# A change to a kernel

A Trainium2 kernel in raw Bass. Each change is traced through the code before it is run; then its result is given, and at the end why.

## The inputs

From the reference program:

~~~python
kernel_name = 'mk_seq_postln_d1_jaxref_r4_87d275'
~~~

The reference program's inputs, by name, type and shape:

~~~text
L0_attn_u: float32 [2, 2048, 512]
L0_attn_W_in: float32 [2184, 512]
L0_attn_conv_w: float32 [1152, 4]
L0_attn_conv_b: float32 [1152]
L0_attn_dt_bias: float32 [8]
L0_attn_A_log: float32 [8]
L0_attn_D: float32 [8]
L0_attn_norm_w: float32 [1024]
L0_attn_W_out: float32 [512, 1024]
L0_ffn_W_up: float32 [2048, 512]
L0_ffn_W_gate: float32 [2048, 512]
L0_ffn_W_down: float32 [512, 2048]
~~~

## The kernel

This version passes the check below. Parts that the changes do not touch are left out, as marked.

~~~python
class Waits:
    def __init__(self, eng):
        self.eng, self.had = eng, {}
    def wait_ge(self, sem, v):
        if v > self.had.get(id(sem), 0):
            self.had[id(sem)] = v
            self.eng.wait_ge(sem, v)
def build_program(nc, uT, un, win, wdt_d, wout, wffn, par, out):
    import concourse.mybir as mybir
    from contextlib import ExitStack
    F32, F32R, BF16 = mybir.dt.float32, mybir.dt.float32r, mybir.dt.bfloat16
    ALU, AF, AX = mybir.AluOpType, mybir.ActivationFunctionType, mybir.AxisListType.X
    mult, add, sub = ALU.mult, ALU.add, ALU.subtract
    ctx = ExitStack()
    NG, NCH = 16, 32
    base = 16512
    top = [0]
    def sb(name, shape, dt=F32, offset=None):
        size = 2 if dt == BF16 else 4
        for s in shape[1:]:
            size *= s
        size = (size + 31) // 32 * 32
        if offset is None:
            offset = top[0]
            top[0] += size
        return nc.alloc_sbuf_tensor_at("s_" + name, shape, dt, offset=base + offset), offset
    NJ = 17
    whi, o_whi = sb("whi", [128, NJ, 4, 128], F32R)
    wlo, o_wlo = sb("wlo", [128, NJ, 4, 128], F32R)
    wlr, _ = sb("wlr", [128, NJ, 4, 128], F32, o_wlo)
    wohi, _ = sb("wohi", [128, 8, 512], F32R)
    wolo, o_wolo = sb("wolo", [128, 8, 512], F32R)
# ... lines 33 to 49 stand in the diff
    hf, _ = sb("hf", [128, 2, 512], F32, o_bcx + 4096)
    xT, o_xT = sb("xT", [128, 3, 8, 128])
    hh, _ = sb("hh", [128, 3, 512], F32R, o_xT)
    hl, _ = sb("hl", [128, 3, 512], F32R, o_xT + 6144)
# ... lines 54 to 57 left out
    ygl, _ = sb("ygl", [128, 8, 128], F32R, o_yg)
    ygh, _ = sb("ygh", [128, 8, 128], F32R)
    x1n[1] = sb("x1n1", [128, 4, 512], F32, o_yg)[0]
    zs, _ = sb("zs", [128, 8, 256])
    st, _ = sb("st", [128, 4, 128])
    cx, _ = sb("cx", [128, 2, 4, 128])
    cd, _ = sb("cd", [128, 2, 256])
    gm, _ = sb("gm", [128, 4, 128])
    btr, _ = sb("btr", [128, 4, 64])
    rr, _ = sb("rr", [128, 3, 512])
# ... lines 68 to 74 stand in the diff
    sc16, _ = sb("sc16", [128, 8, 16])
    dtv, _ = sb("dtv", [128, 2, 16])
    cum, _ = sb("cum", [128, 2, 16])
    ddt, _ = sb("ddt", [128, 2, 16])
# ... lines 79 to 85 stand in the diff
    wsc, _ = sb("wsc", [128, 16])
    wdr, _ = sb("wdr", [128, 4, 32])
    assert base + top[0] <= nc.sbuf_usable_end, top[0]
    ident, tri, ones = pm[:, 0:128], pm[:, 128:256], pm[:, 256:384]
    convw = pm[:, 384:420].rearrange("p (j k) -> p j k", k=4)
    convb, normw, p24 = pm[:, 420:429], pm[:, 429:437], pm[:, 437:461]
    ps = [ctx.enter_context(nc.psum_tensor("ps%d" % i, [128, 512], F32)) for i in range(8)]
    IPB, MISC = ps[0:3], ps[3]
    B0, B2, B3 = ps[4:6], ps[6], ps[7]
    UB, GB, DB = (ps[0], ps[2]), (ps[1], ps[3]), ps[4:8]
    x1d = nc.dram_tensor("x1_scratch", [4096, 512], F32, kind="Internal").ap()
    ctd = nc.dram_tensor("ct_scratch", [16, 16, 128], F32, kind="Internal").ap()
    def sem(name):
        return ctx.enter_context(nc.semaphore(name))
    def sems(name, n):
        return [sem("%s%d" % (name, i)) for i in range(n)]
    d_w, d_wo = sems("d_w", 17), sems("d_wo", 8)
    d_wdt, d_par, d_u, d_ct, d_ws = sem("d_wdt"), sem("d_par"), sem("d_u"), sem("d_ct"), sem("d_ws")
    d_bc, d_r, d_x1, d_xn = sems("d_bc", 2), sems("d_r", 3), sems("d_x1", 3), sems("d_xn", 2)
    d_o = [sems("d_o%d" % i, 4) for i in range(2)]
    s_whi, s_wlo, s_wlop = sem("whi"), sem("wlo_dve"), sem("wlo_pool")
# ... lines 107 to 113 stand in the diff
    s_cte, s_cum, s_G, s_GM = sem("cte"), sem("cum"), sem("G"), sem("GM")
    s_TR, s_xTe, s_gate = sems("TR", 2), sems("xTe", 2), sems("gate", 2)
    s_seg, s_E, s_expbc, s_M, s_Cexp, s_DI = sem("seg"), sem("E"), sem("expbc"), sem("M"), sem("Cexp"), sem("DI")
    s_dd, s_dec, s_wz, s_xw, s_Y, s_Sd = sem("dd"), sem("dec"), sem("wz"), sem("xw"), sem("Y"), sem("Sd")
    s_ST, s_S, s_ygh, s_sq, s_ygl, s_sqsum = sem("ST"), sem("S"), sem("ygh"), sem("sq"), sem("ygl"), sem("sqsum")
    s_SQ, s_ms, s_rs, s_OP, s_r1, s_ln = sem("SQ"), sem("ms"), sem("rs"), sem("OP"), sem("r1"), sem("ln_step")
    s_ve, s_rs1, s_x1 = sem("ve"), sem("rs1"), sem("x1")
    s_wabs, s_wtot, s_WT, s_scl, s_thr = sem("wabs"), sem("wtot"), sem("WT"), sem("scl"), sem("thr")
    s_lt, s_tern = sem("lt"), sem("tern")
    s_T1, s_x1h, s_x1l = sem("T1"), sem("x1h"), sem("x1l")
    s_up, s_gt, s_sil, s_h, s_hh, s_hl = sem("up"), sem("gt"), sem("sil"), sem("h"), sem("hh"), sem("hl")
    s_down, s_D, s_r2 = sem("down"), sem("D"), sem("r2")
    s_ln2c, s_ve2, s_rs2, s_ln2 = sem("ln2_step"), sem("ve2"), sem("rs2"), sem("ln2")
# ... lines 127 to 141 left out
    def program_pe(e):
# ... lines 143 to 147 left out
        def DT(n):
# ... lines 149 to 154 left out
            for k in range(4):
                i = e.matmul(MISC[32 * k:32 * k + 32, 0:256], wdr[:, k, :], uraw[:, k, :], start=True, stop=True)
            i.then_inc(s_DT, 1)
        def dtT(n):
            w.wait_ge(d_par, 16)
            w.wait_ge(s_dte, n + 1)
            for c in range(2):
                i = e.transpose(MISC[:, 128 * c:128 * c + 128], dts[:, 128 * c:128 * c + 128], ident)
            i.then_inc(s_dtT, 1)
        def ip(n, k):
# ... lines 165 to 171 stand in the diff
                else:
                    w.wait_ge(s_wlop, POOL_LO.index(j) + 1)
                m = 0
                for kk in range(4):
                    for wt, u in ((whi, uhi), (whi, ulo), (wlo, uhi)):
                        o = e.matmul(IPB[r % 3][:, 256 * i:256 * i + 256], wt[:, j, kk, :], u[:, kk, :],
                                     start=(m == 0), stop=(m == 11))
                        m += 1
            o.then_inc(s_ip, 1)
        def CUM(n):
            DA = sc16[:, 7, :]
            w.wait_ge(s_dA, n + 1)
            e.matmul(MISC[:, 0:16], tri, DA, start=True, stop=True)
            e.matmul(MISC[0:16, 32:160], DA, tri, start=True, stop=True).then_inc(s_CUM, 1)
        def G(n):
            w.wait_ge(s_silc, 5 * n + 1)
            w.wait_ge(s_cum, n + 1)
            for c in range(2):
                s = slice(128 * c, 128 * c + 128)
                e.matmul(MISC[:, s], bt[0:64, s], cd[0:64, n % 2, s], start=True, stop=True)
            for c in range(2):
                s = slice(128 * c, 128 * c + 128)
                i = e.transpose(MISC[:, 256 + 64 * c:320 + 64 * c], bt[0:64, s], ident[0:64, 0:64])
            i.then_inc(s_G, 1)
        def TR(c, half):
            n = c // 2
            w.wait_ge(s_silc, 5 * n + 5)
            if c % 2:
                w.wait_ge(s_xTe[half], c)
            elif c:
                w.wait_ge(s_gate[half], c)
            for i in range(4):
                o = e.transpose(B0[half][:, 128 * i:128 * i + 128],
                                xact[:, 4 * half + i, 128 * (c % 2):128 * (c % 2) + 128], ident)
            o.then_inc(s_TR[half], 1)
        def Y(c):
            w.wait_ge(s_DI, c + 1)
            later = c + 1 if c % 2 else c + 2
            for half in range(2):
                w.wait_ge(s_xTe[half], later)
                if c % 2:
                    w.wait_ge(s_gate[half], c)
# ... lines 214 to 234 left out
        def SQ(c):
            w.wait_ge(s_sqsum, c + 1)
            w.wait_ge(s_cst, 1)
            if c == NCH - 1:
                w.wait_ge(s_S, c)
                dst = B3[:, 0:1]
            else:
# ... lines 242 to 247 left out
                dst = MISC[:, 0:1]
            e.matmul(dst, sqs[:], cst[:, 1:2], start=True, stop=True).then_inc(s_SQ, 1)
# ... lines 250 to 261 left out
        def WT():
            w.wait_ge(s_wtot, 1)
            w.wait_ge(s_ms, NCH - 2)
            e.matmul(MISC[:, 0:3], ones, wsc[:, 0:3], start=True, stop=True).then_inc(s_WT, 1)
        def T1(g, k):
            bank = (UB, GB)[k % 2][k // 2]
# ... lines 268 to 278 stand in the diff
                w.wait_ge(s_sil, 16 * (g - 1) + (9 if k == 0 else 11))
            else:
                w.wait_ge(s_h, 16 * (g - 1) + (9 if k == 1 else 11))
            for c in range(4):
                o = e.transpose(bank[:, 128 * c:128 * c + 128], x1n[g % 2][:, c, 128 * k:128 * k + 128], ident)
            o.then_inc(s_T1, 1)
        def free_bank(g, j, mi):
# ... lines 286 to 288 left out
            elif j == 11:
                w.wait_ge(s_x1l, 4 * (g + 1) + (1 if mi == 0 else 2) if g < 7 else 32)
                w.wait_ge((s_sil, s_h)[mi], E - 1)
            elif j == 13:
                w.wait_ge(s_x1l, 4 * (g + 1) + (3 if mi == 0 else 4) if g < 7 else 32)
                w.wait_ge((s_sil, s_h)[mi], E - 1)
            elif j in (10, 12):
# ... lines 296 to 298 left out
        def expert(g, j, mi):
            bank = (UB, GB)[mi][parity(j)]
# ... lines 301 to 305 left out
            for k in range(4):
                for x in (x1h, x1l):
                    o = e.matmul(bank[:], tern[:, j, 512 * mi + 128 * k:512 * mi + 128 * k + 128], x[g % 2][:, k, :],
# ... lines 309 to 311 left out
        def down(g, j):
# ... lines 313 to 316 left out
            for c in range(4):
                if j == 0:
                    if g:
                        w.wait_ge(s_r2, 4 * (g - 1) + c + 1)
                    elif c < 2:
                        w.wait_ge(s_gate[c], NCH)
                    elif c == 2:
# ... lines 324 to 342 left out
        DT(0); ip(0, 0); dtT(0); ip(0, 1); ip(0, 2); ip(0, 3); CUM(0); ip(0, 4); G(0)
        ip(0, 5); ip(0, 6); ip(0, 7); ip(0, 8)
        DT(1); dtT(1); TR(0, 0); TR(0, 1); ip(1, 0); ip(1, 1); TR(1, 1); TR(1, 0); CUM(1); ip(1, 2); ip(1, 3)
        ip(1, 4); Y(0); G(1); ST(0); ip(1, 5); Y(1); OP(0); ip(1, 6); SQ(0); ST(1); ip(1, 7); SQ(1)
        TR(2, 1); TR(2, 0); ip(1, 8); TR(3, 0); TR(3, 1)
        for n in range(2, NG):
            c = 2 * n - 2
            DT(n); OP(c - 1); dtT(n); ip(n, 0); ip(n, 1); ip(n, 2); Y(c); CUM(n); ip(n, 3); ip(n, 4); G(n)
            ST(c); ip(n, 5); OP(c); Y(c + 1); ip(n, 6); SQ(c); ST(c + 1); ip(n, 7); SQ(c + 1)
            TR(c + 2, 1); TR(c + 2, 0); ip(n, 8); TR(c + 3, 0); TR(c + 3, 1)
# ... lines 353 to 363 left out
        for g in range(8):
            for j in range(16):
# ... lines 366 to 370 left out
                elif g:
# ... lines 372 to 375 left out
    def program_act(e):
        w = Waits(e)
        def split_in(j):
            w.wait_ge(d_w[j], 16)
            e.activation(whi[:, j, :, :], wlr[:, j, :, :], AF.Copy).then_inc(s_whi, 1)
        def split_out(k):
            w.wait_ge(d_par, 16)
            w.wait_ge(d_wo[k], 16)
            e.activation(wohi[:, k, :], wolr[:, k, :], AF.Copy, scale=normw[:, k:k + 1]).then_inc(s_wohi, 1)
        def expA():
            w.wait_ge(d_par, 16)
            e.activation(negA[:, 0:8], p24[:, 0:8], AF.Exp)
            e.activation(negA[:, 8:16], p24[:, 0:8], AF.Exp).then_inc(s_expA, 1)
        def f_uhi(n):
            w.wait_ge(d_u, 16 * (n + 1))
            w.wait_ge(s_ip, 9 * n)
            e.activation(uhi[:], uraw[:], AF.Copy).then_inc(s_uhi, 1)
        def f_zs(n, q):
            k = 5 + q
            w.wait_ge(s_ip, 9 * n + k + 1)
# ... lines 396 to 427 stand in the diff
        def f_xTe(c, half):
            w.wait_ge(s_TR[half], c + 1)
            if c >= 3:
                w.wait_ge(s_Y, c - 2)
                w.wait_ge(s_xw, c - 2)
            e.activation(xT[:, c % 3, 4 * half:4 * half + 4, :].rearrange("p h s -> p (h s)"),
                         B0[half][:], AF.Copy).then_inc(s_xTe[half], 1)
        def f_seg(c):
            n, odd, m2 = c // 2, c % 2, c % 2
            w.wait_ge(d_bc[m2], bc_n(c))
            w.wait_ge(s_cum, n + 1)
            if c >= 2:
                w.wait_ge(s_Y, c - 1)
                w.wait_ge(s_sqsum, c - 1)
            for h in range(8):
                o = e.activation(mm[:, m2, h, :], bcx[:, m2, h, :], AF.Relu,
                                 bias=cum[:, n % 2, 8 * odd + h:8 * odd + h + 1], scale=-1.0)
            o.then_inc(s_seg, 1)
        def f_E(c):
            m2 = c % 2
            w.wait_ge(s_seg, c + 1)
            e.activation(mm[:, m2, :, :], mm[:, m2, :, :], AF.Exp, scale=-1.0).then_inc(s_E, 1)
# ... lines 450 to 467 left out
        def f_ygh(c):
            w.wait_ge(s_gate[0], c + 1)
            w.wait_ge(s_gate[1], c + 1)
            e.activation(ygh[:], ygr[:], AF.Copy).then_inc(s_ygh, 1)
        def f_sq(c):
            w.wait_ge(s_gate[0], c + 1)
            w.wait_ge(s_gate[1], c + 1)
            e.activation(mm[:, c % 2, :, :], ygr[:], AF.Square).then_inc(s_sq, 1)
        def wabs(i):
            if i >= 48:
                return
            w.wait_ge(d_ws, 16 * (i + 1))
            e.activation(wst[:], wst[:], AF.Abs, accum_out=wsum[:, i:i + 1]).then_inc(s_wabs, 1)
        def f_x1h(g, k):
            bank = (UB, GB)[k % 2][k // 2]
            w.wait_ge(s_T1, 4 * g + (k + 1 if g else (2, 1, 3, 4)[k]))
# ... lines 484 to 490 stand in the diff
                w.wait_ge(s_ST, NCH - 1)
            else:
                w.wait_ge(s_gt, 16 * (g - 1))
            e.activation(x1h[g % 2][:, k, :], bank[:], AF.Copy).then_inc(s_x1h, 1)
        def f_sil(g, j):
# ... lines 496 to 502 left out
            e.activation(sil[:, E % 2, :], UB[parity(j)][:], AF.Silu, scale=wsc[:, 4:5]).then_inc(s_sil, 1)
        def f_hh(g, j):
# ... lines 505 to 513 left out
            e.activation(hh[:, E % 3, :], hf[:, E % 2, :], AF.Copy).then_inc(s_hh, 1)
        f_uhi(0); split_in(16); split_in(8); expA(); split_in(9); split_in(10); f_xe(0, 0); split_in(12)
        split_in(11); f_spexp(0); split_in(13); split_in(14); f_xe(0, 1); split_in(15); split_in(1); split_in(0)
        f_xe(0, 2); split_in(2); split_in(3); split_in(4); f_silc(0, 0); wabs(0); split_in(7); split_in(6)
        split_out(2); f_silc(0, 1); f_xe(0, 3); f_xe(0, 4); split_out(0); split_in(5); f_zs(0, 0)
        f_seg(0); f_silc(0, 2); f_zs(0, 1); f_silc(0, 3); split_out(4); split_out(6); wabs(1)
        f_zs(0, 2); f_uhi(1); f_silc(0, 4); f_zs(0, 3); f_spexp(1); f_E(0); f_xTe(0, 0); f_xTe(0, 1); f_xe(1, 0)
        split_out(3); f_xe(1, 1); f_dec(0); f_xTe(1, 0); f_dec(1); f_seg(1); f_xe(1, 2)
        split_out(1); split_out(5); f_xTe(1, 1); f_E(1); f_silc(1, 0); f_ygh(0); f_sq(0); wabs(2)
        split_out(7); f_silc(1, 1); f_xe(1, 3); f_silc(1, 2); f_xe(1, 4); f_seg(2); f_silc(1, 3); f_sq(1)
        wabs(3); f_ygh(1); f_zs(1, 0); f_silc(1, 4); f_zs(1, 1); f_zs(1, 2); f_xTe(2, 0); f_xTe(2, 1); f_seg(3)
        for n in range(2, NG):
            c = 2 * n - 2
            f_zs(n - 1, 3); f_xTe(c + 1, 1); f_uhi(n); f_E(c); f_E(c + 1); f_xe(n, 0); f_spexp(n); f_dec(c)
# ... lines 528 to 536 stand in the diff
        c = NCH - 2
        f_zs(NG - 1, 3); f_xTe(c + 1, 1); f_E(c + 1); f_xTe(c + 1, 0); f_sq(c); f_x1h(0, 0); f_ygh(c)
        f_x1h(0, 1); f_x1h(0, 3); f_x1h(0, 2); f_sil(0, 0); f_sq(c + 1); f_sil(0, 1); f_ygh(c + 1)
        f_hh(0, 0); f_hh(0, 1); f_sil(0, 2); f_sil(0, 3); f_hh(0, 2); f_hh(0, 3)
# ... lines 541 to 547 left out
    def program_dve(e):
        w = Waits(e)
        taps_done = [0]
        sp_done = [0]
        def split_in(j):
            w.wait_ge(s_whi, WHI_ORDER.index(j) + 1)
            e.tensor_tensor(wlo[:, j, :, :], wlr[:, j, :, :], whi[:, j, :, :].bitcast(F32), sub).then_inc(s_wlo, 1)
        def split_out(k):
# ... lines 556 to 566 stand in the diff
                o = e.tensor_scalar(di[:, h, :], ident, p24[:, 8 + h:9 + h], None, mult)
            o.then_inc(s_di, 1)
        def f_ulo(n):
            w.wait_ge(s_uhi, n + 1)
# ... lines 571 to 590 stand in the diff
        def f_dte(n):
# ... lines 592 to 611 stand in the diff
            e.scalar_tensor_tensor(NEG, NEG, 2.0, X, mult, sub).then_inc(s_neg, 1)
        def f_dA(n):
            X, NEG, EE, RC, SS, QQ, PP, DA = (sc16[:, i, :] for i in range(8))
            g = n % 2
            w.wait_ge(s_spexp, n + 1)
            sp(e.tensor_scalar(RC, EE, 2.0, None, add))
            w.wait_ge(s_sp, sp_done[0])
            sp(e.reciprocal(RC, RC))
            w.wait_ge(s_sp, sp_done[0])
            sp(e.tensor_tensor(SS, EE, RC, mult))
            w.wait_ge(s_sp, sp_done[0])
            sp(e.tensor_tensor(QQ, SS, SS, mult))
            w.wait_ge(s_sp, sp_done[0])
            sp(e.tensor_scalar(PP, QQ, 1.0 / 15, None, mult))
            for d in (13, 11, 9, 7, 5, 3):
                w.wait_ge(s_sp, sp_done[0])
                sp(e.scalar_tensor_tensor(PP, PP, 1.0 / d, QQ, add, mult))
            w.wait_ge(s_sp, sp_done[0])
            e.scalar_tensor_tensor(PP, PP, 1.0, SS, add, mult)
            sp(e.tensor_scalar(X, X, 0.0, None, ALU.max))
            if n >= 2:
                w.wait_ge(s_M, 2 * n - 2)
                w.wait_ge(s_wz, 2 * n - 2)
            w.wait_ge(s_sp, sp_done[0])
            sp(e.scalar_tensor_tensor(dtv[:, g, :], PP, 2.0, X, mult, add))
            w.wait_ge(s_sp, sp_done[0])
            e.tensor_tensor(DA, dtv[:, g, :], negA[:], mult).then_inc(s_dA, 1)
        def f_cte(n):
            w.wait_ge(s_CUM, n + 1)
            w.wait_ge(d_ct, 16 * n)
            w.wait_ge(s_dtT, n + 1)
            e.tensor_copy(cts[:], MISC[0:16, 32:160]).then_inc(s_cte, 1)
            if n >= 2:
                w.wait_ge(s_seg, 2 * n - 2)
                w.wait_ge(s_dd, 2 * n - 2)
            e.tensor_copy(cum[:, n % 2, :], MISC[:, 0:16]).then_inc(s_cum, 1)
        def f_GM(n):
            q0 = (2 * n) % 4
            w.wait_ge(s_G, n + 1)
            if n >= 2:
                w.wait_ge(s_M, 2 * n - 2)
                w.wait_ge(s_ST, 2 * n - 2)
            e.tensor_tensor(gm[:, q0:q0 + 2, :], MISC[:, 0:256].rearrange("p (c s) -> p c s", c=2),
                            tri.unsqueeze(1).to_broadcast([128, 2, 128]), mult)
            e.tensor_copy(btr[:, q0:q0 + 2, :],
                          MISC[:, 256:384].rearrange("p (c n) -> p c n", c=2)).then_inc(s_GM, 1)
        def f_M(c):
            n, odd, m2 = c // 2, c % 2, c % 2
            w.wait_ge(s_E, c + 1)
            w.wait_ge(s_GM, n + 1)
            w.wait_ge(s_dA, n + 1)
            w.wait_ge(s_sp, sp_done[0])
            for h in range(8):
                o = e.scalar_tensor_tensor(mm[:, m2, h, :], mm[:, m2, h, :],
                                           dtv[:, n % 2, 8 * odd + h:8 * odd + h + 1], gm[:, c % 4, :], mult, mult)
            o.then_inc(s_M, 1)
        def f_dd(c):
            n, odd, m2 = c // 2, c % 2, c % 2
            h16 = slice(8 * odd, 8 * odd + 8)
            w.wait_ge(d_bc[m2], bc_n(c))
            w.wait_ge(s_cum, n + 1)
            if c >= 4:
                w.wait_ge(s_wz, c - 3)
            e.tensor_tensor(ddt[:, n % 2, h16], bcx[:, m2, :, 127], cum[:, n % 2, h16], sub).then_inc(s_dd, 1)
        def f_wz(c):
            n, odd = c // 2, c % 2
            h16 = slice(8 * odd, 8 * odd + 8)
            w.wait_ge(s_dec, c + 1)
            w.wait_ge(s_dA, n + 1)
            if c >= 4:
                w.wait_ge(s_xw, c - 3)
            e.tensor_tensor(wz[:, n % 2, h16], ddt[:, n % 2, h16], dtv[:, n % 2, h16], mult).then_inc(s_wz, 1)
# ... lines 684 to 690 stand in the diff
                            mult).then_inc(s_gate[half], 1)
        def f_S(c):
            sv = st[:].rearrange("p h s -> p (h s)")
            w.wait_ge(s_ST, c + 1)
            w.wait_ge(s_S, c)
            if fresh(c):
                o = e.tensor_copy(sv, B3[:])
            else:
                w.wait_ge(s_Sd, n_mixed(c))
                o = e.tensor_tensor(sv, sv, B3[:], add)
            o.then_inc(s_S, 1)
        def f_sqsum(c):
            w.wait_ge(s_sq, c + 1)
            w.wait_ge(s_SQ, c)
            e.tensor_reduce(sqs[:], mm[:, c % 2, :, :].rearrange("p h t -> p t h"), AX, add).then_inc(s_sqsum, 1)
        def f_ms(c):
            w.wait_ge(s_SQ, c + 1)
            if c >= 2:
                w.wait_ge(s_x1, c - 1)
            sq_ps = B3[:, 0:1] if c == NCH - 1 else MISC[:, 0:1]
            e.tensor_scalar(lnb[:, c % 2, 0:1], sq_ps, 1e-5, None, add).then_inc(s_ms, 1)
        def f_r1(c):
            v, r = lnb[:, c % 2, :], rr[:, c % 3, :]
            w.wait_ge(s_OP, c + 1)
            w.wait_ge(s_rs, c + 1)
            w.wait_ge(d_r[c % 3], 16 * (c // 3 + 1))
            e.scalar_tensor_tensor(r, B2[:], v[:, 1:2], r, mult, add).then_inc(s_r1, 1)
            w.wait_ge(s_r1, c + 1)
            e.bn_stats(v[:, 2:8], r).then_inc(s_ln, 1)
            w.wait_ge(s_ln, 2 * c + 1)
            e.bn_aggr(v[:, 8:10], v[:, 2:8]).then_inc(s_ln, 1)
            w.wait_ge(s_ln, 2 * c + 2)
            e.tensor_scalar(v[:, 10:11], v[:, 9:10], 1e-5, None, add).then_inc(s_ve, 1)
        def f_x1(c):
            v, r = lnb[:, c % 2, :], rr[:, c % 3, :]
            w.wait_ge(s_rs1, c + 1)
            e.tensor_scalar(r, r, v[:, 8:9], v[:, 11:12], sub, mult).then_inc(s_x1, 1)
        def wtot():
            w.wait_ge(s_wabs, 48)
            e.tensor_reduce(wsc[:, 0:3], wsum[:].rearrange("p (m i) -> p m i", m=3), AX, add).then_inc(s_wtot, 1)
        def scales():
            w.wait_ge(s_WT, 1)
            e.tensor_scalar(wsc[:, 4:7], MISC[:, 0:3], 1.0 / 1048576.0, 1e-8, mult, add).then_inc(s_scl, 1)
            w.wait_ge(s_scl, 1)
            e.tensor_scalar(wsc[:, 8:11], wsc[:, 4:7], 0.5, None, mult)
            e.tensor_scalar(wsc[:, 11:14], wsc[:, 4:7], -0.5, None, mult)
            e.tensor_tensor(wsc[:, 14:15], wsc[:, 5:6], wsc[:, 6:7], mult).then_inc(s_thr, 1)
        def ternary(j):
            w.wait_ge(d_w[j], 32)
            w.wait_ge(s_thr, 1)
            w.wait_ge(s_G, NG)
# ... lines 742 to 749 left out
        def f_x1l(g, k):
            bank = (UB, GB)[k % 2][k // 2]
            w.wait_ge(s_x1h, 4 * g + (k + 1 if g else (1, 2, 4, 3)[k]))
            e.tensor_tensor(x1l[g % 2][:, k, :], bank[:], x1h[g % 2][:, k, :].bitcast(F32), sub).then_inc(s_x1l, 1)
        def f_h(g, j):
# ... lines 755 to 761 left out
            e.tensor_tensor(hf[:, E % 2, :], sil[:, E % 2, :], GB[parity(j)][:], mult).then_inc(s_h, 1)
# ... lines 763 to 766 left out
        def f_r2(g, c):
            x = x1n[g % 2][:, c, :]
            w.wait_ge(s_D, 4 * g + c + 1)
            e.scalar_tensor_tensor(x, DB[c][:], wsc[:, 14:15], x, mult, add).then_inc(s_r2, 1)
        def f_ve2(g, c):
# ... lines 772 to 780 left out
            w.wait_ge(s_ln2c, 2 * i + 2)
            e.tensor_scalar(v[:, 10:11], v[:, 9:10], 1e-5, None, add).then_inc(s_ve2, 1)
        def f_ln2(g, c):
            v, x = lnb[:, c % 2, :], x1n[g % 2][:, c, :]
            w.wait_ge(s_rs2, 4 * g + c + 1)
            e.tensor_scalar(x, x, v[:, 8:9], v[:, 11:12], sub, mult).then_inc(s_ln2, 1)
        f_ulo(0); split_in(16); split_in(8); f_dte(0); split_in(9); setup(); f_dtr(0); split_in(10); split_in(11)
        f_dA(0); f_taps(0, 0); skip_diag(); f_cte(0); f_taps(0, 1); f_taps(0, 2); f_dd(0); f_taps(0, 3); f_dd(1)
        f_GM(0); split_out(0); f_taps(0, 4)
        f_dte(1); f_ulo(1); split_out(4); f_dtr(1); f_dA(1); split_out(3); f_wz(0); split_out(2); f_cte(1); f_M(0)
        f_wz(1); f_taps(1, 0); f_taps(1, 1); f_M(1); f_gate(0, 0); f_gate(0, 1); split_out(1); split_out(6); f_GM(1)
        f_S(0); split_out(5); split_out(7); f_taps(1, 2); f_sqsum(0); f_dd(2); f_taps(1, 3); f_gate(1, 0)
# ... lines 793 to 804 stand in the diff
        c = NCH - 2
        f_M(c + 1); f_ms(c - 1); f_r1(c - 1); f_gate(c, 0); f_gate(c, 1); f_S(c); scales(); f_sqsum(c); f_x1l(0, 1)
        f_ms(c); ternary(0); f_x1l(0, 0); f_x1l(0, 2); f_x1l(0, 3); ternary(1); f_gate(c + 1, 0); f_gate(c + 1, 1)
        f_x1(c - 1); ternary(2); f_h(0, 0); f_sqsum(c + 1); f_r1(c); f_hl(0, 0); f_h(0, 1); ternary(3)
        f_ms(c + 1); ternary(4); f_r1(c + 1); f_h(0, 2); f_hl(0, 1); f_h(0, 3); ternary(5); f_x1(c)
        f_hl(0, 2); f_hl(0, 3); ternary(6); ternary(7); f_h(0, 4); ternary(8); f_hl(0, 4); f_h(0, 5); f_hl(0, 5)
        f_h(0, 6); ternary(9); f_hl(0, 6); f_h(0, 7); f_hl(0, 7); f_h(0, 8); ternary(10); f_hl(0, 8); f_h(0, 9)
        f_hl(0, 9); ternary(11); ternary(12); f_x1l(1, 0); f_x1l(1, 1); f_h(0, 10); f_x1(c + 1); f_hl(0, 10)
# ... lines 813 to 833 left out
        f_ln2(7, 3)
    def program_pool(e):
        w = Waits(e)
# ... lines 837 to 869 stand in the diff
            n, m2, cols = c // 2, c % 2, slice(128 * (c % 2), 128 * (c % 2) + 128)
            w.wait_ge(s_expbc, n_mixed(c))
            w.wait_ge(s_silc, 5 * n + 1)
            e.tensor_tensor(cx[:, m2, :, :], cx[:, m2, :, :],
                            cd[:, n % 2, cols].unsqueeze(1).to_broadcast([128, 4, 128]), mult).then_inc(s_Cexp, 1)
        def f_DI(c):
            w.wait_ge(s_M, c + 1)
            w.wait_ge(s_di, 1)
            e.tensor_tensor(mm[:, c % 2, :, :], mm[:, c % 2, :, :], di[:], add).then_inc(s_DI, 1)
        def f_xw(c):
            n, odd, m2 = c // 2, c % 2, c % 2
            h16 = slice(8 * odd, 8 * odd + 8)
            w.wait_ge(s_wz, c + 1)
            w.wait_ge(s_xTe[0], c + 1)
            w.wait_ge(s_xTe[1], c + 1)
            if c >= 2:
                w.wait_ge(s_ST, c - 1)
            e.tensor_tensor(xw[:, m2, :, :], xT[:, c % 3, :, :],
                            wz[:, n % 2, h16].unsqueeze(2).to_broadcast([128, 8, 128]), mult).then_inc(s_xw, 1)
        def f_Sd(c):
            if fresh(c):
                return
            n, odd = c // 2, c % 2
            w.wait_ge(s_Y, c + 1)
            w.wait_ge(s_S, c)
            w.wait_ge(s_dec, c + 1)
            e.tensor_tensor(st[:], st[:], dct[:, n % 2, odd, :].unsqueeze(2).to_broadcast([128, 4, 128]),
                            mult).then_inc(s_Sd, 1)
        def f_ygl(c):
            w.wait_ge(s_ygh, c + 1)
            w.wait_ge(s_sq, c + 1)
            e.tensor_tensor(ygl[:], ygr[:], ygh[:].bitcast(F32), sub).then_inc(s_ygl, 1)
        def f_rs(c):
            w.wait_ge(s_ms, c + 1)
            e.tensor_tensor(lnb[:, c % 2, 1:2], lnb[:, c % 2, 0:1], cst[:, 0:1], ALU.pow).then_inc(s_rs, 1)
        def f_rs1(c):
            w.wait_ge(s_ve, c + 1)
            e.tensor_tensor(lnb[:, c % 2, 11:12], lnb[:, c % 2, 10:11], cst[:, 0:1], ALU.pow).then_inc(s_rs1, 1)
        def f_rs2(g, c):
            w.wait_ge(s_ve2, 4 * g + c + 1)
            e.tensor_tensor(lnb[:, c % 2, 11:12], lnb[:, c % 2, 10:11], cst[:, 0:1], ALU.pow).then_inc(s_rs2, 1)
        e.memset(xT[:, 0, 0, :], 0.0).then_inc(s_zeros, 1)
# ... lines 912 to 928 stand in the diff
            if n == NG - 1:
                f_xw(c + 2)
        c = NCH - 2
        f_DI(c); f_Cexp(c + 1); f_rs(c - 1); f_DI(c + 1); f_Sd(c); f_ygl(c); f_rs1(c - 1); f_rs(c)
        f_ygl(c + 1); f_rs1(c); f_rs(c + 1); f_rs1(c + 1)
# ... lines 934 to 936 left out
    def program_sp(e):
# ... lines 938 to 958 left out
        def load_wst(i):
# ... lines 960 to 962 left out
            e.dma_start(wst[:], wffn[i % 16, :, i // 16, :]).then_inc(d_ws, 16)
# ... lines 964 to 970 left out
        def load_tern(j):
            w.wait_ge(s_ip, 9 * NG)
# ... lines 973 to 975 left out
        def load_x1(g):
            for c in range(4 * g, 4 * g + 4):
                w.wait_ge(d_x1[c % 3], 16 * (c // 3 + 1))
            if g == 0:
                w.wait_ge(s_TR[0], NCH)
                w.wait_ge(s_TR[1], NCH)
            elif g == 1:
# ... lines 983 to 993 left out
        for i, j in enumerate(ORDER):
# ... lines 995 to 997 left out
            if i == 2:
                e.dma_start(pm[:], par).then_inc(d_par, 16)
# ... lines 1000 to 1012 left out
        for n in range(2, NG):
            c = 2 * n - 2
            load_bc(c + 2)
            if n < NG - 1:
# ... lines 1017 to 1019 left out
            if n < NG - 1:
# ... lines 1021 to 1037 left out
        w.wait_ge(d_ct, 16 * NG)
# ... lines 1039 to 1100 left out
~~~

## The check

Each version is built for the chip and then run in the instruction-level simulator with its race detector on. The run must end, and the outputs must be finite and agree with the reference within bounds. A version can fail by a data race, a semaphore race, a deadlock, NaN or inf, wrong values, a read of memory that it has not written, or a refusal by the build. The simulator fills memory that was never written with NaN and refuses most reads of bytes that still belong to an earlier tile. The race detector takes semaphore waits and drains, with what follows from them, as order. Queue order serves between TensorE's matmuls and transposes, except in the row-tile case below; on another engine it does not order a compute instruction's write after an earlier compute instruction's read, whatever the distance. It also counts as data races, when nothing orders them, two engines on one PSUM bank and 32-partition quadrant, reads included; two matmuls from different row tiles of one tiling mode into one bank and quadrant; and two Pool instructions in which different Q7 cores both read or both write the same 16 partitions, the cores being counted from each operand's start partition. A wait on an engine's compute instruction covers its earlier compute instructions. Most reads of SBUF or PSUM bytes last written under another tensor's name are refused, padding included.

## Change 1, to the kernel above

~~~diff
--- before.py
+++ after.py
@@ -33,17 +33,18 @@
     wolr, _ = sb("wolr", [128, 8, 512], F32, o_wolo)
     tern, _ = sb("tern", [128, 16, 1536], F32R, o_whi)
     wraw, _ = sb("wraw", [128, 16, 1536], F32, o_whi)
-    xact, o_xact = sb("xact", [128, 8, 256])
+    xact, o_xact = sb("xact", [128, 8, 260])
     x1n = [sb("x1n0", [128, 4, 512], F32, o_xact)[0], None]
     uraw, o_u = sb("uraw", [128, 4, 256])
     uhi, _ = sb("uhi", [128, 4, 256], F32R)
     ulo, _ = sb("ulo", [128, 4, 256], F32R)
-    xpre, _ = sb("xpre", [128, 5, 259])
     x1h = [sb("x1h0", [128, 4, 512], F32R, o_u)[0], None]
+    wst, _ = sb("wst", [128, 512])
+    sb("gap", [128, 512])
     x1l = [sb("x1l0", [128, 4, 512], F32R, o_u + 8192)[0], None]
-    bcacc, o_bc = sb("bcacc", [128, 256])
+    bcacc, o_bc = sb("bcacc", [128, 260])
     bt, _ = sb("bt", [64, 256])
-    wst, _ = sb("wst", [128, 512])
+    sb("gap2", [128, 256])
     ltm, _ = sb("ltm", [128, 3, 512], BF16, o_bc)
     bcx, o_bcx = sb("bcx", [128, 2, 8, 128])
     sil, _ = sb("sil", [128, 2, 512], F32, o_bcx)
@@ -68,7 +69,7 @@
     di, _ = sb("di", [128, 8, 128])
     NP = 384 + 36 + 9 + 8 + 24
     pm, _ = sb("pm", [128, NP])
-    hal, _ = sb("hal", [128, 2, 9, 3])
+    tail, _ = sb("tail", [128, 2, 9, 3])
     dts, o_dts = sb("dts", [128, 256])
     cts, _ = sb("cts", [16, 128], F32, o_dts)
     sqs, _ = sb("sqs", [128, 128])
@@ -79,7 +80,7 @@
     wz, _ = sb("wz", [128, 2, 16])
     dct, _ = sb("dct", [128, 2, 2, 4])
     negA, _ = sb("negA", [128, 16])
-    dtb, _ = sb("dtb", [128, 16])
+    dtb, _ = sb("dtb", [128, 9])
     cst, _ = sb("cst", [128, 4])
     lnb, _ = sb("lnb", [128, 2, 16])
     wsum, _ = sb("wsum", [128, 48])
@@ -107,7 +108,8 @@
     s_wohi, s_wolo = sem("wohi"), sem("wolo")
     s_expA, s_negA, s_di, s_zeros, s_cst = sem("expA"), sem("negA"), sem("di"), sem("zeros"), sem("cst")
     s_uhi, s_ulo = sem("uhi"), sem("ulo")
-    s_ip, s_ipe, s_halo, s_tap3, s_taps, s_silc = sem("ip"), sem("ipe"), sem("halo"), sem("tapthree"), sem("taps"), sem("silc")
+    s_ip, s_xe, s_zs, s_taps, s_silc = sem("ip"), sem("xe"), sem("zs"), sem("taps"), sem("silc")
+    s_edge, s_zero, s_left = sem("edge"), sem("zero"), sem("left")
     s_tap = sem("tap_step")
     s_DT, s_dte, s_dtT, s_dtr, s_neg = sem("DT"), sem("dte"), sem("dtT"), sem("dtr"), sem("neg")
     s_spexp, s_sp, s_dA, s_CUM = sem("spexp"), sem("sp_step"), sem("dA"), sem("CUM")
@@ -165,7 +167,11 @@
             r = 9 * n + k
             w.wait_ge(s_ulo, n + 1)
             if r >= 3:
-                w.wait_ge(s_ipe, r - 2)
+                n3, k3 = (r - 3) // 9, (r - 3) % 9
+                if k3 < 5:
+                    w.wait_ge(s_taps, 5 * n3 + k3 + 1)
+                else:
+                    w.wait_ge(s_zs, 4 * n3 + k3 - 4)
             for i, j in enumerate(IP_TILES[k]):
                 if j in DVE_LO:
                     w.wait_ge(s_wlo, DVE_LO.index(j) + 1)
@@ -268,11 +274,11 @@
             w.wait_ge(d_xn[g % 2], 16 * (g // 2 + 1))
             if g == 0:
                 if k == 0:
-                    w.wait_ge(s_ipe, 9 * NG - 2)
+                    w.wait_ge(s_zs, 4 * NG - 2)
                 elif k == 1:
-                    w.wait_ge(s_ipe, 9 * NG - 1)
+                    w.wait_ge(s_zs, 4 * NG - 1)
                 elif k == 2:
-                    w.wait_ge(s_ipe, 9 * NG)
+                    w.wait_ge(s_zs, 4 * NG)
                 else:
                     w.wait_ge(s_ms, NCH - 1)
             elif k % 2 == 0:
@@ -396,32 +402,37 @@
             w.wait_ge(s_gate[0], 2 * n)
             w.wait_ge(s_gate[1], 2 * n)
             e.activation(zs[:, 2 * q:2 * q + 2, :].rearrange("p a t -> p (a t)"),
-                         IPB[(9 * n + k) % 3][:], AF.Silu).then_inc(s_ipe, 1)
+                         IPB[(9 * n + k) % 3][:], AF.Silu).then_inc(s_zs, 1)
         def f_xe(n, k):
-            nt = 1 if k == 0 else 2
-            s0 = 4 if k == 0 else 2 * (k % 2)
             w.wait_ge(s_ip, 9 * n + k + 1)
+            w.wait_ge(d_par, 16)
             if k == 0:
-                w.wait_ge(s_taps, 5 * n - 4)
-            elif k >= 3:
-                w.wait_ge(s_taps, 5 * n + k - 1)
-            else:
-                w.wait_ge(s_taps, 5 * n + k - 2)
-            e.activation(xpre[:, s0:s0 + nt, 3:259],
-                         IPB[(9 * n + k) % 3][:, 0:256 * nt].rearrange("p (a t) -> p a t", a=nt),
-                         AF.Copy).then_inc(s_ipe, 1)
+                w.wait_ge(s_silc, 5 * n - 4)
+            else:
+                w.wait_ge(s_TR[0], 2 * n)
+                w.wait_ge(s_TR[1], 2 * n)
+            bank = IPB[(9 * n + k) % 3]
+            for i in range(1 if k == 0 else 2):
+                f = 8 if k == 0 else 2 * (k - 1) + i
+                dst = bcacc[:, 0:256] if k == 0 else xact[:, f, 0:256]
+                o = e.activation(dst, bank[:, 256 * i:256 * i + 256], AF.Identity,
+                                 scale=convw[:, f, 3:4], bias=convb[:, f:f + 1])
+            o.then_inc(s_xe, 1)
         def f_silc(n, k):
-            w.wait_ge(s_taps, 5 * n + k + 1)
+            if n % 8:
+                w.wait_ge(s_edge, 5 * (n - 1 - n // 8) + k + 1)
+            else:
+                w.wait_ge(s_taps, 5 * n + k + 1)
             if k == 0:
                 w.wait_ge(s_G, n)
-                e.activation(bt[:, :], bcacc[0:64, :], AF.Silu)
+                e.activation(bt[:, :], bcacc[0:64, 0:256], AF.Silu)
                 if n >= 2:
                     w.wait_ge(s_Cexp, n_mixed(2 * n - 3))
-                e.activation(cd[0:64, n % 2, :], bcacc[64:128, :], AF.Silu)
-                e.activation(cd[64:128, n % 2, :], bcacc[64:128, :], AF.Silu).then_inc(s_silc, 1)
+                e.activation(cd[0:64, n % 2, :], bcacc[64:128, 0:256], AF.Silu)
+                e.activation(cd[64:128, n % 2, :], bcacc[64:128, 0:256], AF.Silu).then_inc(s_silc, 1)
             else:
                 f0 = 2 * (k - 1)
-                e.activation(xact[:, f0:f0 + 2, :], xact[:, f0:f0 + 2, :], AF.Silu).then_inc(s_silc, 1)
+                e.activation(xact[:, f0:f0 + 2, 0:256], xact[:, f0:f0 + 2, 0:256], AF.Silu).then_inc(s_silc, 1)
         def f_spexp(n):
             w.wait_ge(s_neg, n + 1)
             e.activation(sc16[:, 2, :], sc16[:, 1, :], AF.Exp).then_inc(s_spexp, 1)
@@ -484,7 +495,7 @@
             if g == 0:
                 w.wait_ge(s_DT, NG)
                 w.wait_ge(s_ip, 9 * NG)
-                w.wait_ge(s_taps, 5 * NG)
+                w.wait_ge(s_silc, 5 * NG)
             elif g == 1:
                 w.wait_ge(s_OP, NCH)
                 w.wait_ge(s_sqsum, NCH)
@@ -528,9 +539,9 @@
             f_xTe(c + 1, 0); f_dec(c + 1); f_xe(n, 1)
             if n == 2:
                 wabs(4); wabs(5)
-            wabs(3 * n); f_silc(n, 0); f_xe(n, 2); f_ygh(c)
-            f_sq(c); f_xe(n, 3); f_silc(n, 1); wabs(3 * n + 1); f_xe(n, 4); f_silc(n, 2); f_seg(c + 2)
-            f_silc(n, 3); f_sq(c + 1); wabs(3 * n + 2); f_ygh(c + 1); f_silc(n, 4); f_zs(n, 0); f_zs(n, 1); f_zs(n, 2)
+            wabs(3 * n); f_silc(n, 0); f_xe(n, 2); f_silc(n, 1); f_sq(c); f_ygh(c); f_xe(n, 3); f_silc(n, 2)
+            wabs(3 * n + 1); f_xe(n, 4); f_seg(c + 2); f_silc(n, 3); f_silc(n, 4); f_sq(c + 1); wabs(3 * n + 2)
+            f_ygh(c + 1); f_zs(n, 0); f_zs(n, 1); f_zs(n, 2)
             if n == NG - 1:
                 f_dec(c + 2); f_E(c + 2)
             f_xTe(c + 2, 0); f_xTe(c + 2, 1); f_seg(c + 3)
@@ -556,11 +567,15 @@
             w.wait_ge(s_wohi, WOHI_ORDER.index(k) + 1)
             e.scalar_tensor_tensor(wolo[:, k, :], wolr[:, k, :], normw[:, k:k + 1], wohi[:, k, :].bitcast(F32),
                                    mult, sub).then_inc(s_wolo, 1)
+        def sp(o):
+            sp_done[0] += 1
+            o.then_inc(s_sp, 1)
         def setup():
             w.wait_ge(s_expA, 1)
             e.tensor_scalar(negA[:], negA[:], -1.0, None, mult)
-            e.tensor_copy(dtb[:, 0:8], p24[:, 16:24])
-            e.tensor_copy(dtb[:, 8:16], p24[:, 16:24]).then_inc(s_negA, 1)
+            sp(e.tensor_tensor(dtb[:, 0:8], p24[:, 16:24], ident[:, 0:8], mult))
+            w.wait_ge(s_sp, sp_done[0])
+            e.tensor_reduce(dtb[:, 8:9], dtb[:, 0:8], AX, add).then_inc(s_negA, 1)
         def skip_diag():
             w.wait_ge(d_par, 16)
             for h in range(8):
@@ -571,20 +586,19 @@
             e.tensor_tensor(ulo[:], uraw[:], uhi[:].bitcast(F32), sub).then_inc(s_ulo, 1)
         def f_taps(n, k):
             nt = 1 if k == 0 else 2
-            s0 = 4 if k == 0 else 2 * (k % 2)
-            f0 = 8 if k == 0 else 2 * (k - 1)
-            w.wait_ge(s_halo, 5 * n + k + 1)
-            w.wait_ge(s_tap3, 5 * n + k + 1)
+            bank = IPB[(9 * n + k) % 3]
+            w.wait_ge(s_xe, 5 * n + k + 1)
+            w.wait_ge(s_zero, 5 * n + k + 1)
             first = taps_done[0]
-            for tap in range(3):
+            for shift in (1, 2, 3):
                 for i in range(nt):
-                    f = f0 + i
-                    dst = bcacc[:] if k == 0 else xact[:, f, :]
-                    if tap:
-                        w.wait_ge(s_tap, first + (tap - 1) * nt + i + 1)
-                    o = e.scalar_tensor_tensor(dst, xpre[:, s0 + i, tap:tap + 256], convw[:, f, tap:tap + 1], dst,
-                                               mult, add)
-                    if tap < 2:
+                    f = 8 if k == 0 else 2 * (k - 1) + i
+                    dst = bcacc[:, shift:256 + shift] if k == 0 else xact[:, f, shift:256 + shift]
+                    if shift > 1:
+                        w.wait_ge(s_tap, first + (shift - 2) * nt + i + 1)
+                    o = e.scalar_tensor_tensor(dst, bank[:, 256 * i:256 * i + 256], convw[:, f, 3 - shift:4 - shift],
+                                               dst, mult, add)
+                    if shift < 3:
                         taps_done[0] += 1
                         o.then_inc(s_tap, 1)
             o.then_inc(s_taps, 1)
@@ -592,20 +606,13 @@
             w.wait_ge(s_DT, n + 1)
             w.wait_ge(s_dtT, n)
             w.wait_ge(d_ct, 16 * n)
-            e.tensor_copy(dts[:], MISC[:, 0:256]).then_inc(s_dte, 1)
-        def sp(o):
-            sp_done[0] += 1
-            o.then_inc(s_sp, 1)
+            w.wait_ge(s_negA, 1)
+            e.tensor_scalar(dts[:], MISC[:, 0:256], dtb[:, 8:9], None, add).then_inc(s_dte, 1)
         def f_dtr(n):
             X, NEG = sc16[:, 0, :], sc16[:, 1, :]
             w.wait_ge(s_dtT, n + 1)
-            if n:
-                w.wait_ge(s_CUM, n)
-            else:
-                w.wait_ge(s_negA, 1)
+            w.wait_ge(s_CUM, n)
             sp(e.tensor_reduce(X, MISC[:, 0:256].rearrange("p (c k h) -> p c h k", c=2, k=4)[:, :, 0:8, :], AX, add))
-            w.wait_ge(s_sp, sp_done[0])
-            sp(e.tensor_tensor(X, X, dtb[:], add))
             w.wait_ge(s_sp, sp_done[0])
             sp(e.tensor_scalar(NEG, X, 0.0, None, ALU.min))
             w.wait_ge(s_sp, sp_done[0])
@@ -684,7 +691,7 @@
         def f_gate(c, half):
             n = c // 2
             w.wait_ge(s_Y, c + 1)
-            w.wait_ge(s_ipe, 9 * n + 7 + 2 * half)
+            w.wait_ge(s_zs, 4 * n + 2 + 2 * half)
             w.wait_ge(s_OP, c)
             e.tensor_tensor(ygr[:, 4 * half:4 * half + 4, :], B0[half][:].rearrange("p (h s) -> p h s", h=4),
                             zs[:, 4 * half:4 * half + 4, 128 * (c % 2):128 * (c % 2) + 128],
@@ -793,12 +800,12 @@
         f_gate(1, 1); f_taps(1, 4); f_dd(3); f_ms(0); f_sqsum(1); f_r1(0); f_S(1); f_x1(0)
         for n in range(2, NG):
             c = 2 * n - 2
-            f_ms(c - 1); f_dte(n); f_ulo(n); f_M(c); f_dtr(n); f_dA(n); f_wz(c); f_r1(c - 1); f_wz(c + 1)
-            f_taps(n, 0); f_M(c + 1); f_gate(c, 1); f_cte(n); f_gate(c, 0); f_sqsum(c); f_GM(n); f_taps(n, 1)
-            f_taps(n, 2); f_S(c); f_dd(c + 2); f_taps(n, 3); f_gate(c + 1, 1); f_gate(c + 1, 0); f_x1(c - 1)
+            f_ms(c - 1); f_dte(n); f_ulo(n); f_M(c); f_dtr(n); f_r1(c - 1); f_dA(n); f_wz(c); f_wz(c + 1)
+            f_taps(n, 0); f_taps(n, 1); f_M(c + 1); f_gate(c, 0); f_gate(c, 1); f_cte(n); f_taps(n, 2); f_sqsum(c)
+            f_GM(n); f_S(c); f_taps(n, 3); f_taps(n, 4); f_dd(c + 2); f_x1(c - 1); f_gate(c + 1, 0); f_gate(c + 1, 1)
             if n < NG - 1:
                 f_dd(c + 3)
-            f_taps(n, 4); f_ms(c); f_sqsum(c + 1)
+            f_ms(c); f_sqsum(c + 1)
             if n == NG - 1:
                 f_M(c + 2); f_wz(c + 2); wtot()
             f_r1(c); f_S(c + 1); f_x1(c)
@@ -837,33 +844,17 @@
         def split_in(j):
             w.wait_ge(s_whi, WHI_ORDER.index(j) + 1)
             e.tensor_tensor(wlo[:, j, :, :], wlr[:, j, :, :], whi[:, j, :, :].bitcast(F32), sub).then_inc(s_wlop, 1)
-        def f_halo(n, k):
-            nt = 1 if k == 0 else 2
-            s0 = 4 if k == 0 else 2 * (k % 2)
-            f0 = 8 if k == 0 else 2 * (k - 1)
-            w.wait_ge(s_ipe, 9 * n + k + 1)
-            w.wait_ge(s_halo, 5 * n + k - 4)
-            if n % 8 == 0:
-                e.memset(xpre[:, s0:s0 + nt, 0:3], 0.0)
-            else:
-                e.tensor_copy(xpre[:, s0:s0 + nt, 0:3], hal[:, (n - 1) % 2, f0:f0 + nt, :])
-            e.tensor_copy(hal[:, n % 2, f0:f0 + nt, :], xpre[:, s0:s0 + nt, 256:259]).then_inc(s_halo, 1)
-        def f_tapa(n, k):
-            nt = 1 if k == 0 else 2
-            s0 = 4 if k == 0 else 2 * (k % 2)
-            f0 = 8 if k == 0 else 2 * (k - 1)
-            w.wait_ge(d_par, 16)
-            w.wait_ge(s_ipe, 9 * n + k + 1)
-            if k == 0:
-                w.wait_ge(s_silc, 5 * n - 4)
-            else:
-                w.wait_ge(s_TR[0], 2 * n)
-                w.wait_ge(s_TR[1], 2 * n)
-            for i in range(nt):
-                f = f0 + i
-                dst = bcacc[:] if k == 0 else xact[:, f, :]
-                o = e.tensor_scalar(dst, xpre[:, s0 + i, 3:259], convw[:, f, 3:4], convb[:, f:f + 1], mult, add)
-            o.then_inc(s_tap3, 1)
+        def f_edge(n, k):
+            first, nt = (8, 1) if k == 0 else (2 * (k - 1), 2)
+            def cols(a):
+                return bcacc[:, a:a + 3].unsqueeze(1) if k == 0 else xact[:, first:first + 2, a:a + 3]
+            w.wait_ge(s_taps, 5 * n + k + 1)
+            if n % 8:
+                w.wait_ge(s_left, 5 * n + k - 4)
+                e.tensor_tensor(cols(0), cols(0), tail[:, (n - 1) % 2, first:first + nt, :], add).then_inc(s_edge, 1)
+            e.tensor_copy(tail[:, n % 2, first:first + nt, :], cols(256)).then_inc(s_left, 1)
+            w.wait_ge(s_left, 5 * n + k + 1)
+            e.memset(cols(256), 0.0).then_inc(s_zero, 1)
         def f_Cexp(c):
             if fresh(c):
                 return
@@ -912,17 +903,19 @@
         e.memset(cst[:, 0:1], -0.5)
         e.memset(cst[:, 1:2], 1.0 / 1024.0).then_inc(s_cst, 1)
         w.wait_ge(s_cst, 1)
-        f_tapa(0, 0); f_halo(0, 0); split_in(12); split_in(13); split_in(14); f_tapa(0, 1); split_in(0)
-        f_halo(0, 1); split_in(15); f_tapa(0, 2); split_in(1); f_halo(0, 2); split_in(2); split_in(3)
-        split_in(7); f_tapa(0, 3); split_in(6); f_halo(0, 3); split_in(5); split_in(4); f_tapa(0, 4); f_halo(0, 4)
-        f_Cexp(0); f_tapa(1, 0); f_halo(1, 0); f_xw(0); f_tapa(1, 1); f_halo(1, 1); f_DI(0); f_Cexp(1)
-        f_tapa(1, 2); f_halo(1, 2); f_DI(1); f_ygl(0); f_xw(1); f_tapa(1, 3); f_halo(1, 3); f_tapa(1, 4)
-        f_halo(1, 4); f_rs(0); f_ygl(1); f_Sd(1); f_rs1(0)
+        e.memset(bcacc[:, 256:259], 0.0).then_inc(s_zero, 1)
+        for k in range(4):
+            e.memset(xact[:, 2 * k:2 * k + 2, 256:259], 0.0).then_inc(s_zero, 1)
+        f_edge(0, 0); split_in(12); split_in(13); split_in(14); split_in(0)
+        f_edge(0, 1); split_in(15); split_in(1); f_edge(0, 2); split_in(2); split_in(3)
+        split_in(7); split_in(6); f_edge(0, 3); split_in(5); split_in(4); f_edge(0, 4)
+        f_Cexp(0); f_edge(1, 0); f_xw(0); f_edge(1, 1); f_DI(0); f_Cexp(1)
+        f_edge(1, 2); f_DI(1); f_ygl(0); f_xw(1); f_edge(1, 3);
+        f_edge(1, 4); f_rs(0); f_ygl(1); f_Sd(1); f_rs1(0)
         for n in range(2, NG):
             c = 2 * n - 2
-            f_Cexp(c); f_DI(c); f_tapa(n, 0); f_rs(c - 1); f_halo(n, 0); f_tapa(n, 1); f_Sd(c); f_halo(n, 1)
-            f_xw(c); f_tapa(n, 2); f_halo(n, 2); f_ygl(c); f_xw(c + 1); f_rs1(c - 1); f_DI(c + 1); f_Cexp(c + 1)
-            f_tapa(n, 3); f_halo(n, 3); f_tapa(n, 4); f_halo(n, 4); f_rs(c)
+            f_Cexp(c); f_DI(c); f_rs(c - 1); f_edge(n, 0); f_xw(c); f_xw(c + 1); f_edge(n, 1); f_rs1(c - 1); f_Sd(c)
+            f_DI(c + 1); f_Cexp(c + 1); f_edge(n, 2); f_ygl(c); f_edge(n, 3); f_edge(n, 4); f_rs(c)
             if n == NG - 1:
                 f_Cexp(c + 2)
             f_Sd(c + 1); f_ygl(c + 1); f_rs1(c)
~~~

### Trace

1. The hunks in order.
   - Allocation: `xact` becomes [128,8,260] and `bcacc` [128,260]. `xpre` goes, `wst` moves behind `ulo`, and `gap` and `gap2` are added.
   - `hal` becomes `tail`; `dtb` shrinks from 16 to 9 columns.
   - Semaphores: `s_ipe`, `s_halo`, `s_tap3` go; `s_xe`, `s_zs`, `s_edge`, `s_zero`, `s_left` come.
   - PE: `ip` frees a bank by `s_taps` or `s_zs`; `T1` for g=0 waits `s_zs`.
   - ACT: `f_xe` computes tap 3 plus bias straight from PSUM; `f_silc` waits `s_edge` or `s_taps`; `f_x1h` waits `s_silc`; the loop order changes.
   - DVE: `sp` moves up; `setup` builds a masked bias; `f_taps` reads PSUM at shifts 1 to 3; `f_dte` adds the bias and waits `s_negA`; `f_dtr` loses its bias add; `f_gate` waits `s_zs`; the loop from n=2 is reordered.
   - Pool: `f_halo` and `f_tapa` give way to `f_edge`, with five opening memsets.

2. Space and overlays. `xact` is 8·260·4 = 8320 bytes, and `x1n0` needs 8192. From `o_u` come `uraw`, `uhi`, `ulo` at 4096 each, then `wst` 2048 and `gap` 2048, in all 16384. `x1h0` and `x1l0` need 8192 + 8192 = 16384. `bcacc` rounds from 1040 to 1056; with `bt` 1024 and `gap2` 1024 that is 3104, against 3072 for `ltm`. The net change is -5184 + 2048 + 128 + 32 + 1024 = -1952 bytes, so space shrinks.

3. Does `f_x1l(0, 2)` overwrite `wst` while ACT still uses it? On DVE `scales()` comes before it and waits `s_WT`, which follows `s_wtot`, which follows `w.wait_ge(s_wabs, 48)`. All 48 uses are finished, and the question closes there.

4. PE bank release. For r=3, (n3,k3)=(0,0) waits `s_taps` 1. For r=8, k3=5 waits `s_zs` 1. For r=143, r-3=140 gives n3=15, k3=5, hence `s_zs` 61, which is `f_zs(15,0)`. `T1(0,0)` uses ps[0], last used by r=141 (k=6), hence zs(15,1), count 62 = 4·16-2. The counts 63 and 64 match r=142 on ps[1] and r=143 on ps[2]. The ACT read in `f_xe` precedes `s_taps`, because `f_taps` waits `s_xe`.

5. ACT operands. `AF.Identity` takes `[128,1]` scale and bias from `convw` and `convb`, both fp32 in SBUF. The Trainium skill's ScalarE page gives the engine func(scale·in + bias) with per-partition pointers, and PSUM reads are legal. `w.wait_ge(d_par, 16)` covers `pm`. The write to `xact[:, f, 0:256]` waits `s_TR` ≥ 2n, the last transposes of the previous block.

6. Convolution arithmetic. Shift s adds x[t]·w[3-s] at t+s; columns 256 to 258 hold what belongs to the next block. `f_edge` adds the previous `tail` to columns 0 to 2, copies 256:259 out, then zeroes them. The copy and the memset are parted by `w.wait_ge(s_left, 5 * n + k + 1)`. `f_taps(0,0)` needs `s_zero` 1, from the opening memset; `f_taps(1,0)` needs 6, which is `f_edge(0,0)`; `f_taps(15,4)` needs 80, which is `f_edge(14,4)`. `s_edge` for n=1 begins at 1, for n=7 at 31, for n=9 at 36, for n=15 at 66: blocks 0 and 8 add none, as `n - 1 - n // 8` counts. Within `f_taps`, each shift waits the `s_tap` of the same column's previous shift: with nt=2, shift 2 waits first+1 and first+2, shift 3 waits first+3 and first+4. The arithmetic holds.

7. Last-block edges. `f_edge(15,4)` raises `s_edge` before its copy and memset. For f=6 the memset touches bytes 7264 to 7276 of `xact`, which lie in `x1n0`. `load_x1(0)` waits `s_TR` 32, which reaches `s_silc` 80 and `s_edge` 70, not the memset. A later Pool increment seen by SP, such as through `s_x1` 29, would cover it. The SP lines that would show this are left out, so this stays a possible race near the end of the block loop. For `bcacc` under `ltm`, DVE's `f_r1(28)` waits `s_rs` 29, whose Pool instruction follows `f_edge(15,4)`, so that side is ordered.

8. The bias path. `dtb[:, 0:8]` is bias times `ident[:, 0:8]`, so after the reduce column 8 holds bias h on partition h < 8 and 0 elsewhere. DT puts partial sums on partitions 32k+h, so the bias enters only the k=0 partial, and the reduction over k counts it once. Values are right, and `setup` sees `pm` through `s_expA`.

9. When is column 8 written, relative to its first reader? `f_dte` now has:
   `w.wait_ge(s_negA, 1)`
   `e.tensor_scalar(dts[:], MISC[:, 0:256], dtb[:, 8:9], None, add).then_inc(s_dte, 1)`
   The only printed increment of `s_negA` is in `setup`: `e.tensor_reduce(dtb[:, 8:9], ...).then_inc(s_negA, 1)`. Both run on DVE. The opening line of the DVE program is in no hunk and still reads:
   `f_ulo(0); split_in(16); split_in(8); f_dte(0); split_in(9); setup(); f_dtr(0); ...`
   So `f_dte(0)` is issued before `setup()`.

10. Run by hand. `Waits.had` has no entry for `s_negA`, so the first call really emits `eng.wait_ge(s_negA, 1)`. DVE completes `f_ulo(0)`, `split_in(16)` and `split_in(8)`. In `f_dte(0)`, `s_DT` reaches 1 from PE, and `s_dtT` ≥ 0 and `d_ct` ≥ 0 emit nothing. Then `s_negA` is 0. DVE blocks, and the reduce that would raise it sits behind the block in the same stream. The architecture page of the Trainium skill gives each engine its own instruction stream and program counter, so nothing on DVE can pass the wait. Could another engine release it? ACT's `expA` raises `s_expA`, not `s_negA`; Pool's printed code names neither. Before the change the wait stood in `f_dtr(0)`, after `setup()`, which is why the order worked.

11. What follows. `s_dte` stays 0, so PE stops in `dtT(0)` on `w.wait_ge(s_dte, n + 1)`, after `ip(0, 0)`. ACT stops for want of `s_ip` 2 or `s_neg`, and Pool waits for `s_taps` 1 in `f_edge(0, 0)`. No output is produced.

12. Weighing. The race of step 7 is uncertain and lies at block 15, never reached. The self-wait of steps 9 and 10 is met in block 0 on every schedule. Early accesses before it, the opening memsets and `f_xe(0,0)`, touch disjoint columns (256:259 against 0:256). The forecast is a deadlock: DVE waits in `f_dte(0)` for `s_negA`, which its own later `setup()` must raise.

Verdict before the run: it deadlocks (chance of passing: 2 in 100).

### Result

The version deadlocked.

~~~text
DeadlockException: Deadlock detected!
simulate(): machine quiescent with 76 timeline(s) still parked — deadlock:
  core 0 I-10156: parked on SemWait { wait: SyncWait { sync_type: semaphore, id: 173, ant_name: Some("neg"), wait_mode: sem_ge_imm, wait_value: Some(1), wait_reg: None }, receive_overhead_ns: 8 }
  core 0 I-12576: parked on SemWait { wait: SyncWait { sync_type: semaphore, id: 154, ant_name: Some("negA"), wait_mode: sem_ge_imm, wait_value: Some(1), wait_reg: None }, receive_overhead_ns: 7 }
[cut]
~~~

## Trying a fix

Steps 9 and 10 found it: `negA` with `wait_value` 1 is DVE's own wait in `f_dte(0)`, ahead of `setup()`. `neg` with 1 is ACT's `f_spexp(0)`, starved behind it. The other parked timelines are cut. `setup()` has to run before `f_dte(0)`.

~~~diff
--- before.py
+++ after.py
@@ -792,5 +792,5 @@
             w.wait_ge(s_rs2, 4 * g + c + 1)
             e.tensor_scalar(x, x, v[:, 8:9], v[:, 11:12], sub, mult).then_inc(s_ln2, 1)
-        f_ulo(0); split_in(16); split_in(8); f_dte(0); split_in(9); setup(); f_dtr(0); split_in(10); split_in(11)
+        f_ulo(0); split_in(16); split_in(8); setup(); f_dte(0); split_in(9); f_dtr(0); split_in(10); split_in(11)
         f_dA(0); f_taps(0, 0); skip_diag(); f_cte(0); f_taps(0, 1); f_taps(0, 2); f_dd(0); f_taps(0, 3); f_dd(1)
         f_GM(0); split_out(0); f_taps(0, 4)
~~~

`setup()` needs only `s_expA`, which ACT raises after `split_in(8)` without waiting for `s_dte`, so no new cycle forms. The `s_sp` and `s_wlo` counts keep their order. The later loop orders, followed by hand, show no other cycle in printed lines. The main risk is step 7: the memsets of `f_edge(15, k)` may race with the load into `x1n0`, depending on left-out SP waits. A pass is somewhat likelier than not. Chance of passing: 62 in 100.

The patched version passed the check.

The run confirms that `setup()` ahead of `f_dte(0)` ends the deadlock, and no second fault showed; the patched version was not run on a chip. It cures the fault and keeps the whole change: `f_dte(0)` needs the bias anyway. By the printed waits, moving `f_dte(0)` behind `setup()` would serve too; that order was not run. The forecast's "`setup()` needs only `s_expA`" omits its wait on its own `s_sp` step. Its doubt about `x1n0` rested on left-out lines.

## Why change 1 failed

The deciding rule comes from the code and from the Trainium skill's architecture page: each engine has one instruction stream with its own program counter, so a wait cannot be met by a later instruction of the same stream. Before the change the wait stood in `f_dtr(0)`, which the list issues after `setup()`. A chip would hang too, since no other printed instruction raises `s_negA`. That was not run.

The trace in hindsight. The trace's forecast was right; steps 9 and 10 decided it.

Step 11 is false in one place: "ACT stops for want of `s_ip` 2 or `s_neg`". `f_spexp(0)` comes before `f_xe(0, 1)` in ACT's list, so ACT stops at `s_neg` 1.

Step 7's possible race on `xact` under `x1n0` rested on left-out SP lines. The patched version has the same code there and passed, so the check found no race there; the chip was not run.

To carry over. When a change moves a semaphore wait into an earlier helper on the same engine, find the helper that increments that semaphore. If only that engine increments it, check, in the unchanged call list too, that the helper is issued before the first call that waits.
